# Graph edge attention, node linear attention and an expert feed-forward network

A Trainium2 kernel in raw Bass, and a series of changes to it. Each change is traced through the code, then its result is given.

The kernel runs four phases: node projections with linear attention, edge tables, edge attention, and an expert feed-forward network. The edge phase makes V = 250 visits, each pairing one group of 1024 edges with one tile of 128 nodes; every engine runs its own stream over the same visits. Sync loads into four slots and stores `acc`, the pool engine gathers source rows, and the tensor engine forms the terms of the logits, transposes and segment sums. The vector engine scans for segment maxima and merges partial sums by maximum, and the scalar engine applies exponentials and rescaling. Counting semaphores with one or a fixed number of increments per visit order all of them, and most working buffers have two halves chosen by visit parity.

## The inputs

The reference program's inputs, by name, type and shape:

~~~text
x: float32 [6250, 256]
src: int32 [206250]
dst: int32 [206250]
edge_attr_16: float32 [206250, 16]
edge_attr_4: float32 [206250, 4]
L0_gnn_W_n: float32 [256, 256]
L0_gnn_attn_l: float32 [8, 32, 4]
L0_gnn_attn_r: float32 [8, 32, 4]
L0_gnn_attn_m: float32 [8, 16, 4]
L0_mix_Wqkv: float32 [256, 768]
L0_mix_Wout: float32 [256, 256]
L0_mix_gamma: float32 [256]
L0_ffn_Wr: float32 [256, 8]
L0_ffn_br: float32 [8]
L0_ffn_W1: float32 [8, 256, 256]
L0_ffn_b1: float32 [8, 256]
L0_ffn_g1: float32 [8, 256]
L0_ffn_be1: float32 [8, 256]
L0_ffn_m1: float32 [8, 256]
L0_ffn_v1: float32 [8, 256]
L0_ffn_W2: float32 [8, 256, 256]
L0_ffn_b2: float32 [8, 256]
L0_ffn_g2: float32 [8, 256]
L0_ffn_be2: float32 [8, 256]
L0_ffn_m2: float32 [8, 256]
L0_ffn_v2: float32 [8, 256]
L0_ffn_Wo: float32 [8, 256, 256]
L0_ffn_bo: float32 [8, 256]
~~~

## The kernel

This version passes the check below. Parts that the changes do not touch are left out, as marked.

~~~python
from contextlib import ExitStack
import concourse.bass as bass
from concourse import mybir
F32 = mybir.dt.float32
BF16 = mybir.dt.bfloat16
I32 = mybir.dt.int32
U16 = mybir.dt.uint16
F32R = mybir.dt.float32r
ALU = mybir.AluOpType
ACT = mybir.ActivationFunctionType
AX_X = mybir.AxisListType.X
RMAX = bass.bass_isa.ReduceOp.max
P = 128
N = 6250
NT = -(-N // P)
NP = NT * P
LAST = N - (NT - 1) * P
D = 256
KD = D // P
H = 8
DH = D // H
T = 4
HT = H * T
F = 16
E = 206250
C = 8
GE = C * P
G = -(-E // GE)
EP = G * GE
PAD_DST = 8191
V = G + NT - 1
VK = -(-V // P)
VP = VK * P
ROW = D + HT
HW = DH + 1
SUMS = H * HW + H
SLOTS = 4
EARLY = 6
NEG = -1.0e30
SLOPE = 0.2
THIRD = 1.0 / 3.0
FIRST = 6
LN_EPS = 1e-5
BN_EPS = 1e-3
SCALE = DH ** -0.5
X = 8
EL = EP // P
class Kit:
    def __init__(self, nc, ctx):
        self.nc, self.ctx = nc, ctx
    def sb(self, name, shape, dt=F32):
        return self.ctx.enter_context(self.nc.sbuf_tensor(name, shape, dt))
    def ps(self, name, shape, dt=F32):
        return self.ctx.enter_context(self.nc.psum_tensor(name, shape, dt))
    def sem(self, name):
        return self.ctx.enter_context(self.nc.semaphore(name))
def row_of(t, n=1):
    return bass.ds(t, n)
def settle(eng):
    eng.nop(nofuse=True)
def later(t):
    return not (isinstance(t, int) and t < 2)
def tiles(eng, *stages):
    def step(t, s):
        for body, lag in stages:
            if isinstance(t, int) and not 0 <= t - lag < NT:
                continue
            body(t - lag, (s + lag) % 2)
# ... lines 69 to 75 left out
def phase_nodes(nc, io, scr):
    with ExitStack() as ctx:
# ... lines 78 to 176 left out
        def _(sp):
            loads = [
# ... lines 179 to 181 left out
                (wout[:, :, :], io["Wout"].rearrange("(c p) n -> p c n", p=P)),
                (gamma[:, :], io["gamma"].rearrange("(a n) -> a n", a=1).broadcast_to([P, D])),
            ]
            for dst, src in loads:
                sp.dma_start(dst, src).then_inc(weights_in, 16)
            sp.wait_ge(zeroed, 1)
            for h in range(H):
                rows = slice(DH * (h % 4), DH * (h % 4) + DH)
                for side, name in enumerate(("attn_l", "attn_r")):
                    sp.dma_start(bd[rows, h // 4, HT * side + T * h:HT * side + T * h + T],
                                 io[name][h]).then_inc(blocks_in, 16)
            def load_x(t, s):
                if later(t):
                    sp.wait_ge(xn_ok, t - 1)
                sp.dma_start(xin[:, s, :], io["x"][row_of(t), :, :].rearrange("a p n -> (a p) n")) \
                    .then_inc(x_in[s], 16)
            tiles(sp, (load_x, 0))
            def reload(t, s):
                if later(t):
                    sp.wait_ge(mixf_ok, t - 1)
                sp.dma_start(xre[:, s, :], io["x"][row_of(t), :, :].rearrange("a p n -> (a p) n")) \
                    .then_inc(xre_in[s], 16)
# ... lines 204 to 227 left out
            def store_mix(t, s):
                pool.wait_ge(mixf_ok, t + 1)
                pool.wait_ge(ident_ok, 2)
                pool.dma_start(scr["xmix"][row_of(t), :, :].rearrange("a p n -> (a p) n"),
                               mixf[:, s, :]).then_inc(mix_out[s], 16)
# ... lines 233 to 238 left out
        def _(act):
# ... lines 240 to 243 left out
            def spread(t, s):
                act.wait_ge(var_ok, t + 1)
                act.activation(rstd[:, s, :], mv[:, s, 1:2], ACT.Sqrt, bias=eps[:, 0:1]).then_inc(std, 1)
            def turn(t, s):
                act.wait_ge(xnT_ps, t + 1)
                if later(t):
                    act.wait_ge(proj, t - 1)
                act.copy(xnT[:, s, :, :], ps_tr[s][:, :, :]).then_inc(xnT_ok, 1)
# ... lines 252 to 264 left out
            def exp_kq(t, s):
                act.wait_ge(ksub, t + 1)
                act.activation(kexp[:, s, :], kexp[:, s, :], ACT.Exp).then_inc(kexp_ok, 1)
                q = qtile[:, row_of(t), :].rearrange("p a n -> p (a n)")
                act.wait_ge(qsub, t + 1)
                act.activation(q, q, ACT.Exp).then_inc(qexp, 1)
            tiles(act, (exp_kq, 0))
            def turn_q(t, s):
                act.wait_ge(qT_ps, t + 1)
                if later(t):
                    act.wait_ge(out_mm, t - 1)
                act.copy(qT[:, s, :, :], ps_tr[s][:, :, :]).then_inc(qT_ok, 1)
            def deviate(t, s):
                act.wait_ge(ln_var, t + 1)
                act.activation(rstd[:, s, :], mv[:, s, 1:2], ACT.Sqrt, bias=eps[:, 0:1]).then_inc(ln_std, 1)
            tiles(act, (turn_q, 0), (deviate, 2))
        @block.vector
        def _(dve):
            def measure(t, s):
                dve.wait_ge(x_in[s], (t - s) * 8 + 16)
                dve.bn_stats(st[:, s, :], xin[:, s, :]).then_inc(stats, 1)
                dve.wait_ge(stats, t + 1)
                settle(dve)
                dve.bn_aggr(mv[:, s, :], st[:, s, :]).then_inc(var_ok, 1)
# ... lines 289 to 320 left out
            def shift(t, s):
# ... lines 322 to 328 left out
                dve.wait_ge(qmax_ok, t + 1)
                dve.tensor_tensor(q, q, qmax[:, s, :].unsqueeze(2).broadcast_to([P, H, DH]),
                                  ALU.subtract).then_inc(qsub, 1)
            def sum_q(t, s):
                dve.wait_ge(qexp, t + 1)
                settle(dve)
                dve.tensor_reduce(qsum[:, s, :], qtile[:, row_of(t), :].rearrange("p a (h d) -> p (a h) d", h=H),
                                  AX_X, ALU.add).then_inc(qsum_ok, 1)
                dve.wait_ge(qsum_ok, t + 1)
                dve.reciprocal(qrs[:, row_of(t), :].rearrange("p a h -> p (a h)"), qsum[:, s, :]).then_inc(qrec, 1)
# ... lines 339 to 342 left out
            for c in range(KD):
                for j in range(4):
                    r = slice(DH * j, DH * j + DH)
                    dve.tensor_copy(ctx_sb[r, c, DH * j:DH * j + DH],
                                    ps_ft[c][r, P * c + DH * j:P * c + DH * j + DH]).then_inc(ctx_c, 1)
                dve.reciprocal(rsum[:, c:c + 1], ps_ft[c][:, D:D + 1]).then_inc(rsum_ok, 1)
            dve.wait_ge(ctxT_ps, 1)
# ... lines 350 to 355 left out
            def soften(t, s):
                dve.wait_ge(qrec, NT)
                if later(t):
                    dve.wait_ge(qT_ps, t - 1)
                dve.tensor_tensor(qsm[:, s, :].rearrange("p (h d) -> p h d", h=H),
                                  qtile[:, row_of(t), :].rearrange("p a (h d) -> p (a h) d", h=H),
                                  qrs[:, row_of(t), :].rearrange("p a h -> p (a h)").unsqueeze(2)
                                  .broadcast_to([P, H, DH]), ALU.mult).then_inc(qsm_ok, 1)
            def measure_out(t, s):
                dve.wait_ge(out_mm, t + 1)
                dve.bn_stats(st[:, s, :], ps_v[s][:, 0:D]).then_inc(ln_st, 1)
                dve.wait_ge(ln_st, t + 1)
                settle(dve)
                dve.bn_aggr(mv[:, s, :], st[:, s, :]).then_inc(ln_var, 1)
# ... lines 370 to 394 left out
            def turn(t, s):
                pe.wait_ge(xn_ok, t + 1)
                if later(t):
                    pe.wait_ge(xnT_ok, t - 1)
                for k in range(KD):
                    last = pe.transpose(ps_tr[s][:, k, :], xn[:, s, k * P:k * P + P], ident[:, :])
                last.then_inc(xnT_ps, 1)
# ... lines 402 to 444 left out
            def turn_q(t, s):
                pe.wait_ge(qsm_ok, t + 1)
                if later(t):
                    pe.wait_ge(qT_ok, t - 1)
                for k in range(KD):
                    last = pe.transpose(ps_tr[s][:, k, :], qsm[:, s, k * P:k * P + P], ident[:, :])
                last.then_inc(qT_ps, 1)
# ... lines 452 to 460 left out
def phase_edge_tables(nc, io, scr):
    with ExitStack() as ctx:
# ... lines 463 to 491 left out
        def _(sp):
            for dst, name in ((d_em, "dst_em"), (dn_em, "dst_next_em"), (d_lin, "dst_lin"), (dp_lin, "dst_prev_lin")):
                sp.dma_start(dst[:, :], io[name].rearrange("(p n) -> p n", p=P)).then_inc(loaded, 16)
            sp.dma_start(gf[:, :], io["group_first"].rearrange("(a n) -> a n", a=1).broadcast_to([P, G - 1])) \
                .then_inc(loaded, 16)
            sp.wait_ge(dm_ok, 1)
# ... lines 498 to 514 left out
        def _(pool):
            pool.iota(gidx[:, :], pattern=[[1, G - 1]], base=1, channel_multiplier=0).then_inc(iotas, 1)
            pool.iota(vcol[:, :], pattern=[[P, VK]], base=0, channel_multiplier=1).then_inc(iotas, 1)
        @block.vector
        def _(dve):
# ... lines 520 to 523 left out
            dve.wait_ge(step, 1)
            dve.tensor_scalar(pen[:, :], same[:, :], NEG, None, ALU.mult).then_inc(pen_ok, 1)
            dve.tensor_single_scalar(gt[:, :], gf[:, :], 7, ALU.arith_shift_right).then_inc(step, 1)
            dve.wait_ge(iotas, 2)
# ... lines 528 to 539 left out
def phase_edges(nc, io, scr):
    with ExitStack() as ctx:
# ... lines 542 to 547 left out
        nodeid = sb("nodeid", [P, VP])
        fresh = sb("fresh", [P, VP])
        pcol_i = sb("pcol_i", [P, 1], I32)
        pcol = sb("pcol", [P, 1])
        ident = sb("ident2", [P, P])
        bdm = sb("bdm", [C * F, C * HT])
        idx = sb("idx", [P, SLOTS, C], I32)
        a4 = sb("a4", [P, SLOTS, C * T])
        a16 = sb("a16", [C * F, SLOTS, P])
        dme = sb("dme", [P, SLOTS, C])
        d16r = sb("d16r", [P, SLOTS, GE], U16)
        penr = sb("penr", [H, SLOTS, GE + 1], BF16)
        er3 = sb("er3e", [P, SLOTS, 3 * HT], BF16)
        gat = sb("gat", [P, SLOTS, C, ROW])
        ohT = sb("ohT", [P, 2, GE], BF16)
        identb = sb("identb", [P, P], BF16)
        oh = sb("oh", [P, SLOTS, C, P])
        zm = sb("zm", [P, 2, C * HT])
        lg = sb("lg", [P, 2, C * H])
        e = sb("e", [P, 2, C * H])
        runm = sb("runm", [H, 2, GE])
        dlt = sb("dlt", [P, 2, C * H])
        msg = sb("msg", [P, 2, C, SUMS])
        acc = sb("acc", [P, 2, SUMS])
        absn = sb("absn", [P, 2, H])
        mm = sb("mm", [P, 2, 2, H])
        dd = sb("dd", [P, 2, 2, H])
        sc = sb("sc", [P, 2, 2, H])
        ps_z = [ps(f"ps_z{i}", [P, 512]) for i in range(2)]
        ps_e = ps("ps_e", [P, 1024])
        ps_m = ps("ps_m", [P, 512])
        ps_p = ps_m[:, 2 * C * H:3 * C * H].rearrange("p (c h) -> p c h", h=H)
        ps_o = ps("ps_o", [P, C, P], BF16)
        ps_s = [ps(f"ps_s{i}", [P, 512]) for i in range(2)]
        tables_in = sem("g_tables_in")
        blocks_in = sem("g_blocks_in")
        pool_step = sem("g_pool_step")
        zeroed = sem("g_zeroed")
        pool_ok = sem("g_pool_ok")
        setup = sem("g_setup")
        setup_ok = sem("g_setup_ok")
        in_ = [sem(f"g_in{i}") for i in range(SLOTS)]
        gathered = [sem(f"g_gathered{i}") for i in range(SLOTS)]
        ohT_ok = sem("g_ohT_ok")
        oh_ps = sem("g_oh_ps")
        oh_ok = sem("g_oh_ok")
        z_mm = sem("g_z_mm")
        zm_ok = sem("g_zm_ok")
        lg_ok = sem("g_lg_ok")
        e_ok = sem("g_e_ok")
        eT_ps = sem("g_eT_ps")
        runf_ok = sem("g_runf_ok")
        runm_ok = sem("g_runm_ok")
        m_ps = sem("g_m_ps")
        dlt_ok = sem("g_dlt_ok")
        mend_ok = sem("g_mend_ok")
        p_ok = sem("g_p_ok")
        pw_ok = sem("g_pw_ok")
        msg_ok = sem("g_msg_ok")
        sums = sem("g_sums")
        small = sem("g_small")
        dd_ok = sem("g_dd_ok")
        sc_ok = sem("g_sc_ok")
        max_ok = sem("g_max_ok")
        scaled = sem("g_scaled")
        acc_ok = sem("g_acc_ok")
        acc_out = [sem(f"g_acc_out{i}") for i in range(2)]
        LOADS = 7
        block = ctx.enter_context(nc.Block())
        def visits(eng, step):
            for v in range(FIRST):
                step(v, v % SLOTS)
            with eng.Fori(0, (V - FIRST) // SLOTS - 1) as k:
                for u in range(SLOTS):
                    step(k * SLOTS + (FIRST + u), (FIRST + u) % SLOTS)
            for v in range(V - SLOTS, V):
                step(v, v % SLOTS)
        @block.sync
        def _(sp):
            sp.dma_start(vg[:, :], scr["visit_group"].rearrange("(a n) -> a n", a=1)).then_inc(tables_in, 16)
            sp.dma_start(vt[:, :], scr["visit_tile"].rearrange("(a n) -> a n", a=1)).then_inc(tables_in, 16)
            sp.dma_start(tvb[:, 1:VP + 1], scr["visit_tile_f"].rearrange("(a n) -> a n", a=1)
                         .broadcast_to([P, VP])).then_inc(tables_in, 16)
            sp.wait_ge(zeroed, 1)
            for c in range(C):
# ... lines 633 to 635 left out
            def loads(g, t, s, before):
# ... lines 637 to 640 left out
                sp.dma_start(dme[:, s, :], scr["dm"][row_of(g), :, :].rearrange("a p c -> (a p) c")).then_inc(in_[s], 16)
                sp.dma_start(d16r[:, s, :], scr["dst16"].rearrange("(g n) -> g n", n=GE)[row_of(g), :]
                             .broadcast_to([P, GE])).then_inc(in_[s], 16)
                sp.dma_start(penr[:, s, :], scr["pen"][row_of(g * GE, GE + 1)].rearrange("(a n) -> a n", a=1)
                             .broadcast_to([H, GE + 1])).then_inc(in_[s], 16)
                sp.dma_start(er3[:, s, :], scr["er"][row_of(t), :, :].rearrange("a p c -> (a p) c")).then_inc(in_[s], 16)
            def store(t, v, before):
                before()
                sp.dma_start(scr["acc"][row_of(t), :, :].rearrange("a p c -> (a p) c"),
                             acc[:, v, :]).then_inc(acc_out[v], 16)
            def of_visit(table, v, most):
                return sp.value_load(table[0:1, row_of(v)], min_val=0, max_val=most)
            for v in range(SLOTS):
                loads(of_visit(vg, v, G - 1), of_visit(vt, v, NT - 1), v, lambda: None)
            def step(v, s):
                g = of_visit(vg, v + SLOTS, G - 1)
                t = of_visit(vt, v + SLOTS, NT - 1)
                storing = not (isinstance(v, int) and v < 2)
                if storing:
                    t_before = of_visit(vt, v - 2, NT - 1)
                def slot_free():
                    sp.wait_ge(msg_ok, v + 1)
                    sp.wait_ge(z_mm, v + 1)
                    settle(sp)
                def summed():
                    sp.wait_ge(acc_ok, v - 1)
                    settle(sp)
                    if not (isinstance(v, int) and v == 2):
                        sp.wait_ge(acc_out[(s + 1) % 2], (v - 2 + (0 if s % 2 == 0 else 1)) * 8)
                    settle(sp)
                if storing:
                    store(t_before, s % 2, summed)
                loads(g, t, s, slot_free)
# ... lines 674 to 678 left out
            for v in range(V - SLOTS - 2, V):
                t_now = of_visit(vt, v, NT - 1)
                sp.wait_ge(acc_ok, v + 1)
                sp.wait_ge(acc_out[(v + 1) % 2], 16 * ((v + 1) // 2))
                sp.dma_start(scr["acc"][row_of(t_now), :, :].rearrange("a p c -> (a p) c"),
                             acc[:, v % 2, :]).then_inc(acc_out[v % 2], 16)
            sp.wait_ge(acc_out[0], 16 * (V // 2))
            sp.wait_ge(acc_out[1], 16 * (V // 2))
# ... lines 687 to 691 left out
            pool.wait_ge(pool_step, 1)
            pool.affine_select(out=ident[:, :], in_=ident[:, :], compare_op=ALU.not_equal, fill=1.0,
                               base=0, pattern=[[-1, P]], channel_multiplier=1).then_inc(pool_ok, 1)
            pool.wait_ge(pool_ok, 2)
            pool.tensor_copy(identb[:, :], ident[:, :]).then_inc(pool_ok, 1)
            def gather(v, s):
                pool.wait_ge(in_[s], (v - s) * (4 * LOADS) + 16 * LOADS)
                pool.wait_ge(pool_ok, 3)
                settle(pool)
                for c in range(C):
                    pool.indirect_dma_start(
                        out=gat[:, s, c, :], out_offset=None, in_=scr["table_rows"],
                        in_offset=bass.IndirectOffsetOnAxis(ap=idx[:, s, c:c + 1], axis=0),
                    ).then_inc(gathered[s], 16)
            visits(pool, gather)
        @block.scalar
        def _(act):
            def weights(v, s):
                b = s % 2
                act.wait_ge(dlt_ok, v + 1)
                act.wait_ge(mend_ok, v + 1)
                act.activation(ps_p, dlt[:, b, :].rearrange("p (c h) -> p c h", h=H), ACT.Exp,
                               scale=THIRD).then_inc(pw_ok, 1)
                act.activation(msg[:, b, :, 0:H * HW].rearrange("p c (h w) -> p c h w", w=HW)[:, :, :, DH],
                               dlt[:, b, :].rearrange("p (c h) -> p c h", h=H), ACT.Exp,
                               scale=THIRD).then_inc(p_ok, 1)
            def one_hot(v, s):
                act.wait_ge(oh_ps, v + 1)
                if not (isinstance(v, int) and v < SLOTS):
                    act.wait_ge(sums, v - (SLOTS - 1))
                act.copy(oh[:, s, :, :], ps_o[:, 0:C, :]).then_inc(oh_ok, 1)
            def rescale(v, s):
                b, o = s % 2, (s + 1) % 2
                act.wait_ge(dd_ok, v + 1)
                act.activation(sc[:, b, :, :], dd[:, b, :, :], ACT.Exp, scale=THIRD).then_inc(sc_ok, 1)
                act.wait_ge(sc_ok, v + 1)
                for h in range(H):
                    cols = slice(h * HW, h * HW + HW)
                    act.mul(ps_s[b][:, cols], ps_s[b][:, cols], sc[:, b, 1, h:h + 1]).then_inc(scaled, 1)
                    act.mul(acc[:, b, cols], acc[:, o, cols], sc[:, b, 0, h:h + 1]).then_inc(scaled, 1)
            one_hot(0, 0)
            def step(v, s):
                if not (isinstance(v, int) and v == V - 1):
                    one_hot(v + 1, (s + 1) % SLOTS)
                if not (isinstance(v, int) and v < 2):
                    rescale(v - 2, (s - 2) % SLOTS)
                weights(v, s)
            visits(act, step)
            rescale(V - 2, (V - 2) % SLOTS)
            rescale(V - 1, (V - 1) % SLOTS)
        @block.vector
        def _(dve):
            dve.memset(acc[:, :, :], 0.0).then_inc(setup, 1)
            dve.memset(tvb[:, 0:1], -1.0).then_inc(setup, 1)
            dve.wait_ge(pool_ok, 3)
            dve.wait_ge(tables_in, 48)
            dve.tensor_copy(pcol[:, :], pcol_i[:, :]).then_inc(setup, 1)
            dve.tensor_scalar(tbase[:, :], tvb[:, 1:VP + 1], float(P), None, ALU.mult).then_inc(setup, 1)
            dve.wait_ge(setup, 4)
            dve.tensor_scalar(nodeid[:, :], tbase[:, :], pcol[:, 0:1], None, ALU.add).then_inc(setup, 1)
            dve.tensor_tensor(fresh[:, :], tvb[:, 1:VP + 1], tvb[:, 0:VP], ALU.not_equal).then_inc(setup, 1)
            dve.wait_ge(setup, 6)
            dve.tensor_scalar(fresh[:, :], fresh[:, :], 2.0 * NEG, None, ALU.mult).then_inc(setup_ok, 1)
            dve.wait_ge(setup_ok, 1)
            def select(v, s):
                b = s % 2
                dve.wait_ge(in_[s], (v - s) * (4 * LOADS) + 16 * LOADS)
                if not (isinstance(v, int) and v < 2):
                    dve.wait_ge(oh_ps, v - 1)
                dve.tensor_scalar(ohT[:, b, :], d16r[:, s, :], nodeid[:, row_of(v)], None,
                                  ALU.is_equal).then_inc(ohT_ok, 1)
            select(0, 0)
            select(1, 1)
            def step(v, s):
                number = isinstance(v, int)
                b, o = s % 2, (s + 1) % 2
                merging = not (number and v < 2)
                w, ps_w = v - 2, (s - 2) % SLOTS % 2
                assert ps_w == b
                mrg = ps_s[b][:, 0:H * HW].rearrange("p (h w) -> p h w", w=HW)
                dve.wait_ge(z_mm, v + 1)
                dve.tensor_tensor(
                    zm[:, b, :].rearrange("p (c h t) -> p c h t", c=C, h=H),
                    ps_z[b][:, 0:C * HT].rearrange("p (c h t) -> p c h t", c=C, h=H),
                    a4[:, s, :].rearrange("p (c t) -> p c t", c=C).unsqueeze(2).broadcast_to([P, C, H, T]),
                    ALU.mult).then_inc(zm_ok, 1)
                if merging:
                    dve.wait_ge(sums, w + 1)
                    dve.tensor_scalar(absn[:, b, :], mrg[:, :, DH], 0.5, NEG, ALU.is_lt,
                                      ALU.mult).then_inc(small, 1)
                    dve.tensor_scalar(mm[:, b, 0, :], acc[:, o, H * HW:SUMS], fresh[:, row_of(w)], None,
                                      ALU.add).then_inc(small, 1)
                dve.wait_ge(zm_ok, v + 1)
                dve.tensor_reduce(lg[:, b, :], zm[:, b, :].rearrange("p (q t) -> p q t", t=T),
                                  AX_X, ALU.add).then_inc(lg_ok, 1)
                if merging:
                    dve.wait_ge(small, w * 3 + 2)
                    dve.tensor_tensor(mm[:, b, 1, :], ps_s[b][:, H * HW:SUMS], absn[:, b, :],
                                      ALU.add).then_inc(small, 1)
                dve.wait_ge(lg_ok, v + 1)
                dve.scalar_tensor_tensor(e[:, b, :], lg[:, b, :], SLOPE, lg[:, b, :], ALU.mult,
                                         ALU.max).then_inc(e_ok, 1)
                if merging:
                    dve.wait_ge(small, w * 3 + 3)
                    if not (number and v < 4):
                        dve.wait_ge(acc_out[b], (w - b) * 8)
                    dve.tensor_tensor(acc[:, b, H * HW:SUMS], mm[:, b, 0, :], mm[:, b, 1, :],
                                      ALU.max).then_inc(max_ok, 1)
                if not (number and v == 0):
                    messages(v - 1, (s - 1) % SLOTS)
                if merging:
                    dve.wait_ge(max_ok, w + 1)
                    below_new_maximum(b)
                dve.wait_ge(eT_ps, v + 1)
                if not (number and v < 2):
                    dve.wait_ge(m_ps, v - 1)
                dve.tensor_tensor_scan(ps_e[0:H, 0:GE], penr[:, s, 0:GE], ps_e[0:H, 0:GE], NEG,
                                       ALU.add, ALU.max).then_inc(runf_ok, 1)
                dve.wait_ge(runf_ok, v + 1)
                dve.tensor_tensor_scan(runm[:, b, ::-1], penr[:, s, GE:0:-1], ps_e[0:H, GE - 1::-1], NEG,
                                       ALU.add, ALU.max).then_inc(runm_ok, 1)
                if not (number and v >= V - 2):
                    select(v + 2, (s + 2) % SLOTS)
                dve.wait_ge(m_ps, v + 1)
                if merging:
                    dve.wait_ge(sums, v - 1)
                dve.tensor_tensor(dlt[:, b, :], e[:, b, :], ps_m[:, 0:C * H], ALU.subtract).then_inc(dlt_ok, 1)
                dve.tensor_tensor(msg[:, b, :, H * HW:SUMS],
                                  ps_m[:, 0:C * H].rearrange("p (c h) -> p c h", c=C),
                                  dme[:, s, :].unsqueeze(2).broadcast_to([P, C, H]),
                                  ALU.mult).then_inc(mend_ok, 1)
                if merging:
                    join(w, s)
            def messages(v, s):
                dve.wait_ge(pw_ok, v + 1)
                dve.wait_ge(gathered[s], (v - s) * (4 * C) + 16 * C)
                m4 = msg[:, s % 2, :, 0:H * HW].rearrange("p c (h w) -> p c h w", w=HW)
                dve.tensor_tensor(m4[:, :, :, 0:DH],
                                  gat[:, s, :, 0:D].rearrange("p c (h d) -> p c h d", h=H),
                                  ps_p.unsqueeze(3).broadcast_to([P, C, H, DH]),
                                  ALU.mult).then_inc(msg_ok, 1)
            def below_new_maximum(b):
                dve.tensor_tensor(dd[:, b, :, :], mm[:, b, :, :],
                                  acc[:, b, H * HW:SUMS].unsqueeze(1).broadcast_to([P, 2, H]),
                                  ALU.subtract).then_inc(dd_ok, 1)
            def join(v, s):
                b = s % 2
                dve.wait_ge(scaled, v * (2 * H) + 2 * H)
                dve.tensor_tensor(acc[:, b, 0:H * HW], acc[:, b, 0:H * HW], ps_s[b][:, 0:H * HW],
                                  ALU.add).then_inc(acc_ok, 1)
            def merge_alone(v, s):
                b, o = s % 2, (s + 1) % 2
                dve.wait_ge(sums, v + 1)
                dve.tensor_scalar(absn[:, b, :], ps_s[b][:, 0:H * HW].rearrange("p (h w) -> p h w", w=HW)[:, :, DH],
                                  0.5, NEG, ALU.is_lt, ALU.mult).then_inc(small, 1)
                dve.tensor_scalar(mm[:, b, 0, :], acc[:, o, H * HW:SUMS], fresh[:, row_of(v)], None,
                                  ALU.add).then_inc(small, 1)
                dve.wait_ge(small, v * 3 + 2)
                dve.tensor_tensor(mm[:, b, 1, :], ps_s[b][:, H * HW:SUMS], absn[:, b, :],
                                  ALU.add).then_inc(small, 1)
                dve.wait_ge(small, v * 3 + 3)
                dve.wait_ge(acc_out[b], (v - b) * 8)
                dve.tensor_tensor(acc[:, b, H * HW:SUMS], mm[:, b, 0, :], mm[:, b, 1, :], ALU.max).then_inc(max_ok, 1)
                dve.wait_ge(max_ok, v + 1)
                below_new_maximum(b)
                join(v, s)
            visits(dve, step)
            messages(V - 1, (V - 1) % SLOTS)
            merge_alone(V - 2, (V - 2) % SLOTS)
            merge_alone(V - 1, (V - 1) % SLOTS)
        @block.tensor
        def _(pe):
# ... lines 864 to 872 left out
                pe.wait_ge(ohT_ok, v + 1)
                for c in range(C):
                    for part in range(3):
                        pe.matmul(ps_z[b][:, c * HT:(c + 1) * HT], ohT[:, b, c * P:(c + 1) * P],
                                  er3[:, s, part * HT:(part + 1) * HT], start=False,
                                  stop=False, skip_group_check=True)
                if not (isinstance(v, int) and v < 1):
                    pe.wait_ge(oh_ok, v)
                settle(pe)
                for c in range(C):
                    last = pe.transpose(ps_o[:, c, :], ohT[:, b, c * P:(c + 1) * P], identb[:, :])
                last.then_inc(oh_ps, 1)
            def source_terms(v, s):
                pe.wait_ge(gathered[s], (v - s) * (4 * C) + 16 * C)
                pe.matmul(ps_z[s % 2][:, 0:C * HT].rearrange("p (c n) -> p c n", c=C), ident[:, :],
                          gat[:, s, :, D:ROW], start=False, stop=True, skip_group_check=True).then_inc(z_mm, 1)
            def turn_logits(v, s):
                b = s % 2
                pe.wait_ge(e_ok, v + 1)
                if not (isinstance(v, int) and v < 1):
                    pe.wait_ge(runm_ok, v)
                for c in range(C):
                    last = pe.transpose(ps_e[0:H, c * P:(c + 1) * P], e[:, b, c * H:(c + 1) * H], ident[:, :])
                last.then_inc(eT_ps, 1)
            def turn_maxima(v, s):
                b = s % 2
                pe.wait_ge(runm_ok, v + 1)
                if not (isinstance(v, int) and v < 1):
                    pe.wait_ge(mend_ok, v)
                settle(pe)
                for c in range(C):
                    last = pe.transpose(ps_m[:, c * H:(c + 1) * H], runm[0:H, b, c * P:(c + 1) * P],
                                        ident[0:H, 0:H])
                last.then_inc(m_ps, 1)
            def segment_sums(v, s, chunks):
                b = s % 2
                if chunks[0] == 0:
                    pe.wait_ge(msg_ok, v + 1)
                    pe.wait_ge(p_ok, v + 1)
                    pe.wait_ge(mend_ok, v + 1)
                    pe.wait_ge(oh_ok, v + 1)
                    if not (isinstance(v, int) and v < 2):
                        pe.wait_ge(acc_ok, v - 1)
                for c in chunks:
                    last = pe.matmul(ps_s[b][:, 0:SUMS], oh[:, s, c, :], msg[:, b, c, :],
                                     start=(c == 0), stop=(c == C - 1), skip_group_check=True)
                if c == C - 1:
                    last.then_inc(sums, 1)
            edge_terms(0, 0)
            source_terms(0, 0)
            def step(v, s):
                more = not (isinstance(v, int) and v == V - 1)
                if more:
                    edge_terms(v + 1, (s + 1) % SLOTS)
                turn_logits(v, s)
                if not (isinstance(v, int) and v == 0):
                    segment_sums(v - 1, (s - 1) % SLOTS, range(0, EARLY))
                turn_maxima(v, s)
                if more:
                    source_terms(v + 1, (s + 1) % SLOTS)
                if not (isinstance(v, int) and v == 0):
                    segment_sums(v - 1, (s - 1) % SLOTS, range(EARLY, C))
            visits(pe, step)
            segment_sums(V - 1, (V - 1) % SLOTS, range(C))
def phase_ffn(nc, io, scr):
    B = 4
    NB = -(-NT // B)
    with ExitStack() as ctx:
# ... lines 941 to 948 left out
        bn = sb("bn", [P, 10, X * KD])
        sc = sb("fsc", [P, 2, X * KD])
        sh = sb("fsh", [P, 2, X * KD])
        ident = sb("ident3", [P, P])
# ... lines 953 to 1027 left out
        def halves(n):
            return -(-n // 2)
        FULL = NT // B
# ... lines 1031 to 1058 left out
        def _(sp):
            sp.dma_start(bn[:, :, :], io["bn"].rearrange("p (k n) -> p k n", k=10)).then_inc(bn_in, 16)
            sp.dma_start(wr[:, :, :], io["Wr"].rearrange("(c p) n -> p c n", p=P)).then_inc(weights_in, 16)
            sp.dma_start(brb[:, :], io["br"].rearrange("(a n) -> a n", a=1).broadcast_to([P, X])).then_inc(weights_in, 16)
            sp.dma_start(bo[:, :], io["bo"]).then_inc(weights_in, 16)
            def load(b, n):
                if not (isinstance(b, int) and b == 0):
                    sp.wait_ge(x2_ok, b)
                sp.dma_start(am[:, 0:n, :], scr["acc"][row_of(b * B, n), :, :].rearrange("a p c -> p a c")).then_inc(in_, 16)
                sp.dma_start(xm[:, 0:n, :], scr["xmix"][row_of(b * B, n), :, :].rearrange("a p c -> p a c")).then_inc(in_, 16)
            def load_weights(x):
                if x >= 2:
                    sp.wait_ge(w_parts, 3 * (x - 1))
                for i, name in enumerate(("W1", "W2", "Wo")):
                    sp.dma_start(w_raw[:, x % 2, i, :, :],
                                 io[name][x].rearrange("(c p) n -> p c n", p=P)).then_inc(w_in[x % 2], 16)
# ... lines 1075 to 1108 left out
        def _(act):
            act.wait_ge(bn_in, 16)
            act.wait_ge(pool_ok, 3)
            for layer in range(2):
                act.activation(sc[:, layer, :], bn[:, 5 * layer + 4, :], ACT.Sqrt, bias=eps[:, 1:2]).then_inc(bn_sd, 1)
            act.wait_ge(bn_ok, 2)
            def prepare(b, s, n, x):
# ... lines 1116 to 1121 left out
                elif x == 5:
                    act.wait_ge(ls_ok, b + 1)
                    act.activation(lo[:, 0:n, :], lo[:, 0:n, :], ACT.Exp).then_inc(le_ok, 1)
            def relu(b, n, x, layer, hid, raw):
                for m in range(KD):
                    act.activation(hid[:, m, 0:n * P], ps_h[2 * layer + m][:, 0:n * P], ACT.Relu,
                                   bias=sh[:, layer, x * KD + m:x * KD + m + 1],
                                   scale=sc[:, layer, x * KD + m:x * KD + m + 1]).then_inc(raw, 1)
            def up(b, s, n, x):
                act.wait_ge(h1_ps, b * X + (x + 1))
                if not (isinstance(b, int) and b == 0 and x == 0):
                    act.wait_ge(h1_ok, b * X + x)
                relu(b, n, x, 0, h1, h1_raw)
            def middle(b, s, n, x):
                act.wait_ge(h2_ps, b * X + (x + 1))
                if not (isinstance(b, int) and b == 0 and x == 0):
                    act.wait_ge(h2_ok, b * X + x)
                relu(b, n, x, 1, h2, h2_raw)
            blocks(act, prepare, up, middle, lambda b, s, n, x: None)
        @block.vector
        def _(dve):
            dve.wait_ge(bn_sd, 2)
            dve.reciprocal(sc[:, :, :], sc[:, :, :]).then_inc(bn_step, 1)
            for layer in range(2):
                dve.tensor_tensor(sh[:, layer, :], bn[:, 5 * layer, :], bn[:, 5 * layer + 3, :],
                                  ALU.subtract).then_inc(bn_step, 1)
            dve.wait_ge(bn_step, 3)
            for layer in range(2):
                dve.tensor_tensor(sc[:, layer, :], sc[:, layer, :], bn[:, 5 * layer + 1, :], ALU.mult).then_inc(bn_step, 1)
            dve.wait_ge(bn_step, 5)
            dve.tensor_tensor(sh[:, :, :], sh[:, :, :], sc[:, :, :], ALU.mult).then_inc(bn_step, 1)
            dve.wait_ge(bn_step, 6)
            for layer in range(2):
                dve.tensor_tensor(sh[:, layer, :], sh[:, layer, :], bn[:, 5 * layer + 2, :], ALU.add).then_inc(bn_ok, 1)
            dve.wait_ge(weights_in, 16 * 3)
            def split(hi, lo, whole, top, of, parts):
                dve.tensor_copy(hi, whole).then_inc(top, 1)
                dve.wait_ge(top, of)
                dve.tensor_tensor(lo, whole, hi.bitcast(F32), ALU.subtract).then_inc(parts, 1)
            def split_weights(x):
                dve.wait_ge(w_in[x % 2], 48 * (x // 2 + 1))
                for i in range(3):
                    split(w_hi[i][:, x, :, :], w_lo[i][:, x, :, :], w_raw[:, x % 2, i, :, :], w_top, 3 * x + i + 1, w_parts)
            def prepare(b, s, n, x):
                heads = am[:, 0:n, 0:H * HW].rearrange("p a (h w) -> p a h w", w=HW)
                if x == 0:
                    dve.wait_ge(in_, b * 32 + 32)
                    dve.tensor_scalar(rs[:, 0:n, :], heads[:, :, :, DH], 1e-30, None, ALU.max).then_inc(r0, 1)
                    dve.wait_ge(r0, b + 1)
                    dve.reciprocal(rs[:, 0:n, :], rs[:, 0:n, :]).then_inc(r1, 1)
                    dve.wait_ge(r1, b + 1)
                    for a in range(n):
                        dve.tensor_tensor(x2[:, s, a, :].rearrange("p (h d) -> p h d", h=H), heads[:, a, :, 0:DH],
                                          rs[:, a, :].unsqueeze(2).broadcast_to([P, H, DH]), ALU.mult).then_inc(v_ok, 1)
                    dve.wait_ge(v_ok, b * B + n)
                    dve.tensor_tensor(x2[:, s, 0:n, :], x2[:, s, 0:n, :], xm[:, 0:n, :], ALU.add).then_inc(x2_ok, 1)
# ... lines 1178 to 1195 left out
                elif x == 4:
                    dve.wait_ge(rt_ps, b + 1)
                    dve.tensor_tensor(lo[:, 0:n, :], ps_t[:, 0, 0:n * X].rearrange("p (a x) -> p a x", x=X),
                                      brb[:, :].unsqueeze(1).broadcast_to([P, n, X]), ALU.add).then_inc(lo_ok, 1)
                    dve.wait_ge(lo_ok, b + 1)
                    dve.tensor_reduce(lm[:, 0:n], lo[:, 0:n, :], AX_X, ALU.max).then_inc(lm_ok, 1)
                    dve.wait_ge(lm_ok, b + 1)
                    dve.tensor_tensor(lo[:, 0:n, :], lo[:, 0:n, :], lm[:, 0:n].unsqueeze(2).broadcast_to([P, n, X]),
                                      ALU.subtract).then_inc(ls_ok, 1)
                    split(xnT_hi[:, s, :, 0:n * P], xnT_lo[:, s, :, 0:n * P], xnT[:, :, 0:n * P], xnT_top, b + 1, xnT_parts)
                elif x == 5:
# ... lines 1207 to 1210 left out
                    dve.wait_ge(lrec_ok, b + 1)
                    dve.tensor_tensor(w[:, s, 0:n, :], lo[:, 0:n, :], lm[:, 0:n].unsqueeze(2).broadcast_to([P, n, X]),
                                      ALU.mult).then_inc(w_ok, 1)
                elif x == 6:
# ... lines 1215 to 1221 left out
            def up(b, s, n, x):
                dve.wait_ge(h1_raw, b * (2 * X) + (2 * x + 2))
                if not (isinstance(b, int) and b == 0 and x < 2):
                    dve.wait_ge(h2_ps, b * X + (x - 1))
                split(h1_hi[:, x % 2, :, 0:n * P], h1_lo[:, x % 2, :, 0:n * P], h1[:, :, 0:n * P],
                      h1_top, b * X + (x + 1), h1_ok)
# ... lines 1228 to 1251 left out
        def _(pe):
# ... lines 1253 to 1281 left out
            def in_parts(out, a_hi, a_lo, b_hi, b_lo, start, stop):
                pe.matmul(out, a_hi, b_hi, start=start, stop=False)
                pe.matmul(out, a_hi, b_lo, start=False, stop=False)
                return pe.matmul(out, a_lo, b_hi, start=False, stop=stop)
            def layer(done, src_hi, src_lo, i, x, n):
                for m in range(KD):
                    for k in range(KD):
                        cols = slice(m * P, (m + 1) * P)
                        last = in_parts(ps_h[2 * i + m][:, 0:n * P], w_hi[i][:, x, k, cols], w_lo[i][:, x, k, cols],
                                        src_hi[:, k, 0:n * P], src_lo[:, k, 0:n * P], k == 0, k == KD - 1)
                last.then_inc(done, 1)
            def up(b, s, n, x):
                if isinstance(b, int) and b == 0:
                    pe.wait_ge(w_parts, 3 * x + 1)
                if not (isinstance(b, int) and b == 0 and x == 0):
                    pe.wait_ge(h1_raw, b * (2 * X) + 2 * x)
                pe.wait_ge(xnT_parts, b + 1)
                layer(h1_ps, xnT_hi[:, s, :, :], xnT_lo[:, s, :, :], 0, x, n)
# ... lines 1300 to 1322 left out
INPUTS = {
    "x": ((NT, P, D), F32), "W_n": ((D, D), F32), "W_nT": ((D, D), F32),
    "attn_l": ((H, DH, T), F32), "attn_r": ((H, DH, T), F32), "attn_m": ((H, F, T), F32),
    "Wqkv": ((D, 3 * D), F32), "Wout": ((D, D), F32), "gamma": ((D,), F32),
    "src": ((G, P, C), I32), "a4": ((G, P, C * T), F32), "a16": ((G, C * F, P), F32),
# ... lines 1328 to 1332 left out
SCRATCH = {
    "table": ((NT, P, ROW), F32), "er": ((NT, P, 3 * HT), BF16), "xmix": ((NT, P, D), F32),
    "dm": ((G, P, C), F32), "dst16": ((EP,), U16), "pen": ((EP + 1,), BF16),
    "visit_group": ((VP,), I32), "visit_tile": ((VP,), I32), "visit_tile_f": ((VP,), F32),
    "acc": ((NT, P, SUMS), F32),
}
def build(nc):
    io = {n: nc.dram_tensor(f"in_{n}", s, dt, kind="ExternalInput").ap() for n, (s, dt) in INPUTS.items()}
    io["out"] = nc.dram_tensor("out", (N, D), F32, kind="ExternalOutput").ap()
    scr = {n: nc.dram_tensor(f"scratch_{n}", s, dt).ap() for n, (s, dt) in SCRATCH.items()}
    scr["table_rows"] = scr["table"].rearrange("t p c -> (t p) c")
    phase_nodes(nc, io, scr)
    phase_edge_tables(nc, io, scr)
    phase_edges(nc, io, scr)
    phase_ffn(nc, io, scr)
def lay_out(i):
    import numpy as np
    def edges(a, fill=0):
        a = np.asarray(a)
        out = np.full((EP,) + a.shape[1:], fill, a.dtype)
        out[:E] = a
        return out
    def edge_major(a):
        return a.reshape(G, C, P).transpose(0, 2, 1)
    dst = edges(i["dst"], PAD_DST)
    following = np.full(EP, -1, dst.dtype)
    following[:-1] = dst[1:]
    following[GE - 1::GE] = -1
    before = np.full(EP, -1, dst.dtype)
    before[1:] = dst[:-1]
# ... lines 1363 to 1367 left out
    laid = {
# ... lines 1369 to 1372 left out
        "dst_em": edge_major(dst).reshape(-1), "dst_next_em": edge_major(following).reshape(-1),
        "dst_lin": dst, "dst_prev_lin": before, "group_first": dst[GE::GE], "bn": bn.reshape(P, 10 * X * KD),
    }
    for n in ("W_n", "attn_l", "attn_r", "attn_m"):
# ... lines 1377 to 1382 left out
def kernel(**inputs):
    import concourse.bacc as bacc
    from concourse.bass_utils import run_bass_kernel_spmd
    nc = bacc.Bacc("TRN2", target_bir_lowering=False, num_devices=1)
    build(nc)
    r = run_bass_kernel_spmd(nc, [lay_out(inputs)], core_ids=[0])
    return r.results[0]["out"]
~~~

## The check

Each version is built for the chip and then run in the instruction-level simulator with its race detector on. The run must end, and the outputs must be finite and agree with the reference within bounds. A version can fail by a data race (a PSUM bank conflict among them), a semaphore race, a deadlock, NaN or inf, wrong values, a read of memory that it has not written, or a refusal by the build. The simulator fills memory that was never written with NaN and refuses most reads of bytes that still belong to an earlier tile.

## Change 1, to the kernel above

~~~diff
--- before.py
+++ after.py
@@ -565,6 +565,7 @@
         zm = sb("zm", [P, 2, C * HT])
         lg = sb("lg", [P, 2, C * H])
         e = sb("e", [P, 2, C * H])
+        runf = sb("runf", [H, 2, GE])
         runm = sb("runm", [H, 2, GE])
         dlt = sb("dlt", [P, 2, C * H])
         msg = sb("msg", [P, 2, C, SUMS])
@@ -573,6 +574,7 @@
         mm = sb("mm", [P, 2, 2, H])
         dd = sb("dd", [P, 2, 2, H])
         sc = sb("sc", [P, 2, 2, H])
+        tmp = sb("tmp", [P, 2, H * HW])
         ps_z = [ps(f"ps_z{i}", [P, 512]) for i in range(2)]
         ps_e = ps("ps_e", [P, 1024])
         ps_m = ps("ps_m", [P, 512])
@@ -709,9 +711,6 @@
             def weights(v, s):
                 b = s % 2
                 act.wait_ge(dlt_ok, v + 1)
-                act.wait_ge(mend_ok, v + 1)
-                act.activation(ps_p, dlt[:, b, :].rearrange("p (c h) -> p c h", h=H), ACT.Exp,
-                               scale=THIRD).then_inc(pw_ok, 1)
                 act.activation(msg[:, b, :, 0:H * HW].rearrange("p c (h w) -> p c h w", w=HW)[:, :, :, DH],
                                dlt[:, b, :].rearrange("p (c h) -> p c h", h=H), ACT.Exp,
                                scale=THIRD).then_inc(p_ok, 1)
@@ -727,7 +726,7 @@
                 act.wait_ge(sc_ok, v + 1)
                 for h in range(H):
                     cols = slice(h * HW, h * HW + HW)
-                    act.mul(ps_s[b][:, cols], ps_s[b][:, cols], sc[:, b, 1, h:h + 1]).then_inc(scaled, 1)
+                    act.mul(tmp[:, b, cols], ps_s[b][:, cols], sc[:, b, 1, h:h + 1]).then_inc(scaled, 1)
                     act.mul(acc[:, b, cols], acc[:, o, cols], sc[:, b, 0, h:h + 1]).then_inc(scaled, 1)
             one_hot(0, 0)
             def step(v, s):
@@ -805,10 +804,10 @@
                 dve.wait_ge(eT_ps, v + 1)
                 if not (number and v < 2):
                     dve.wait_ge(m_ps, v - 1)
-                dve.tensor_tensor_scan(ps_e[0:H, 0:GE], penr[:, s, 0:GE], ps_e[0:H, 0:GE], NEG,
+                dve.tensor_tensor_scan(runf[:, b, :], penr[:, s, 0:GE], ps_e[0:H, 0:GE], NEG,
                                        ALU.add, ALU.max).then_inc(runf_ok, 1)
                 dve.wait_ge(runf_ok, v + 1)
-                dve.tensor_tensor_scan(runm[:, b, ::-1], penr[:, s, GE:0:-1], ps_e[0:H, GE - 1::-1], NEG,
+                dve.tensor_tensor_scan(runm[:, b, ::-1], penr[:, s, GE:0:-1], runf[:, b, ::-1], NEG,
                                        ALU.add, ALU.max).then_inc(runm_ok, 1)
                 if not (number and v >= V - 2):
                     select(v + 2, (s + 2) % SLOTS)
@@ -823,12 +822,12 @@
                 if merging:
                     join(w, s)
             def messages(v, s):
-                dve.wait_ge(pw_ok, v + 1)
+                dve.wait_ge(p_ok, v + 1)
                 dve.wait_ge(gathered[s], (v - s) * (4 * C) + 16 * C)
                 m4 = msg[:, s % 2, :, 0:H * HW].rearrange("p c (h w) -> p c h w", w=HW)
                 dve.tensor_tensor(m4[:, :, :, 0:DH],
                                   gat[:, s, :, 0:D].rearrange("p c (h d) -> p c h d", h=H),
-                                  ps_p.unsqueeze(3).broadcast_to([P, C, H, DH]),
+                                  m4[:, :, :, DH:HW].broadcast_to([P, C, H, DH]),
                                   ALU.mult).then_inc(msg_ok, 1)
             def below_new_maximum(b):
                 dve.tensor_tensor(dd[:, b, :, :], mm[:, b, :, :],
@@ -837,7 +836,7 @@
             def join(v, s):
                 b = s % 2
                 dve.wait_ge(scaled, v * (2 * H) + 2 * H)
-                dve.tensor_tensor(acc[:, b, 0:H * HW], acc[:, b, 0:H * HW], ps_s[b][:, 0:H * HW],
+                dve.tensor_tensor(acc[:, b, 0:H * HW], acc[:, b, 0:H * HW], tmp[:, b, :],
                                   ALU.add).then_inc(acc_ok, 1)
             def merge_alone(v, s):
                 b, o = s % 2, (s + 1) % 2
@@ -890,7 +889,7 @@
                 b = s % 2
                 pe.wait_ge(e_ok, v + 1)
                 if not (isinstance(v, int) and v < 1):
-                    pe.wait_ge(runm_ok, v)
+                    pe.wait_ge(runf_ok, v)
                 for c in range(C):
                     last = pe.transpose(ps_e[0:H, c * P:(c + 1) * P], e[:, b, c * H:(c + 1) * H], ident[:, :])
                 last.then_inc(eT_ps, 1)
@@ -908,7 +907,6 @@
                 b = s % 2
                 if chunks[0] == 0:
                     pe.wait_ge(msg_ok, v + 1)
-                    pe.wait_ge(p_ok, v + 1)
                     pe.wait_ge(mend_ok, v + 1)
                     pe.wait_ge(oh_ok, v + 1)
                     if not (isinstance(v, int) and v < 2):
~~~

This change puts the forward scan in `runf`, the rescaled sums in `tmp`, lets `messages` take its weights from `msg`, and drops or replaces the matching waits on `pw_ok`, `mend_ok`, `p_ok` and `runm_ok`. Two things are to be checked: whether `ps_e` has no reader left once `runf_ok` lets `turn_logits` overwrite it, and whether `msg_ok` alone orders `segment_sums` after the weight column's write.

`turn_logits` writes `ps_e` with 8 transposes per visit, and the forward scan reads it into `runf[:, b, :]`. The backward scan takes `runf[:, b, ::-1]` from SBUF. `runf_ok` rises once per visit, on the forward scan, so `pe.wait_ge(runf_ok, v)` passes once visits 0 to v - 1 have been scanned. Their only read of `ps_e` is over, and the overwrite meets no reader.

`weights` writes column 32 of each head's 33 in `msg` and raises `p_ok`. `messages` waits `dve.wait_ge(p_ok, v + 1)`, multiplies by that column and raises `msg_ok`, so `pe.wait_ge(msg_ok, v + 1)` stands behind the column's write through two semaphores. `weights` no longer touches `ps_m`, and the instruction raising `mend_ok` writes `msg` columns 264 to 271, past the last weight column 263, so `weights` needs no `mend_ok` wait.

`join` of visit v - 2 was the last reader of `tmp` half `b`. `segment_sums` of visit v waits for it at `acc_ok` v - 1, and `rescale` follows through `sums` and `dd_ok`.

Verdict: it passes the check.

Result: the version passed the check.

## Change 2, to the kernel above

~~~diff
--- before.py
+++ after.py
@@ -823,7 +823,7 @@
                 if merging:
                     join(w, s)
             def messages(v, s):
-                dve.wait_ge(pw_ok, v + 1)
+                dve.wait_ge(p_ok, v + 1)
                 dve.wait_ge(gathered[s], (v - s) * (4 * C) + 16 * C)
                 m4 = msg[:, s % 2, :, 0:H * HW].rearrange("p c (h w) -> p c h w", w=HW)
                 dve.tensor_tensor(m4[:, :, :, 0:DH],
~~~

This change makes `messages` wait on `p_ok`, raised by the second activation in `weights`, instead of `pw_ok`, raised by the first. Two things are to be checked: whether `p_ok` at `v + 1` also guarantees that the first activation's write to `ps_p` has landed, and whether `ps_p` keeps that visit's weights until `messages` has read them.

`weights` issues two activations with no wait between them: the first writes `ps_p` and raises `pw_ok`, the second writes the weight column of `msg` and raises `p_ok`. Each semaphore rises once per visit. The Trainium skill's PSUM page states that the ScalarE and VectorE queues are strict FIFO and that an increment attached to an engine instruction fires on its completion. The first stands ahead of the second in that queue, so count v + 1 of `p_ok` finds the first activation of visit v finished too.

`ps_p` is columns 128 to 191 of `ps_m`, one copy for all visits. Its next write is the first activation of visit v + 1, which waits `dlt_ok` at v + 2. In vector `step` v + 1, `messages` for visit v stands ahead of the subtraction raising that count, so the read is over. `turn_maxima` of visit v + 1 writes columns 0 to 63 of the same bank, and it waits `runm_ok` at v + 2, raised by a scan also queued behind `messages`. The weights stay whole until they are read.

Verdict: it passes the check.

Result: the version passed the check.

## Change 3, on top of change 1

~~~diff
--- before.py
+++ after.py
@@ -578,7 +578,6 @@
         ps_z = [ps(f"ps_z{i}", [P, 512]) for i in range(2)]
         ps_e = ps("ps_e", [P, 1024])
         ps_m = ps("ps_m", [P, 512])
-        ps_p = ps_m[:, 2 * C * H:3 * C * H].rearrange("p (c h) -> p c h", h=H)
         ps_o = ps("ps_o", [P, C, P], BF16)
         ps_s = [ps(f"ps_s{i}", [P, 512]) for i in range(2)]
         tables_in = sem("g_tables_in")
@@ -768,6 +767,8 @@
                 w, ps_w = v - 2, (s - 2) % SLOTS % 2
                 assert ps_w == b
                 mrg = ps_s[b][:, 0:H * HW].rearrange("p (h w) -> p h w", w=HW)
+                if not (number and v == 0):
+                    messages(v - 1, (s - 1) % SLOTS)
                 dve.wait_ge(z_mm, v + 1)
                 dve.tensor_tensor(
                     zm[:, b, :].rearrange("p (c h t) -> p c h t", c=C, h=H),
@@ -796,8 +797,6 @@
                         dve.wait_ge(acc_out[b], (w - b) * 8)
                     dve.tensor_tensor(acc[:, b, H * HW:SUMS], mm[:, b, 0, :], mm[:, b, 1, :],
                                       ALU.max).then_inc(max_ok, 1)
-                if not (number and v == 0):
-                    messages(v - 1, (s - 1) % SLOTS)
                 if merging:
                     dve.wait_ge(max_ok, w + 1)
                     below_new_maximum(b)
~~~

This change deletes the `ps_p` view and moves the call of `messages` for the previous visit to the start of the vector engine's `step`, before the `z_mm` wait. Two things are to be checked: whether the `p_ok` and `gathered` counts `messages` awaits are reached without vector work now queued behind it, and whether `segment_sums` has finished reading the `msg` half that `messages` overwrites.

`messages` at the head of `step` v serves visit v - 1 and waits `p_ok` at v. `weights` of visit v - 1 raises it after `dlt_ok` v, from vector `step` v - 1. Ahead of it on the scalar queue, `rescale` of visit v - 3 needs `dd_ok` v - 2, also from `step` v - 1, and `one_hot` of visit v needs `sums` v - 3, which `step` v - 1 has passed, and `oh_ps` v + 1. `edge_terms` raises `oh_ps` ahead of `source_terms`, whose `z_mm` v + 1 the version it starts from awaited first in `step` v, so no vector work of `step` v feeds it. The `gathered` count is the one `source_terms` of visit v - 1 awaited before `z_mm` v, which `step` v - 1 has passed.

The overwritten `msg` half was last read by `segment_sums` of visit v - 3. Before its subtraction, vector `step` v - 1 waits `sums` at v - 2, raised by that visit's last matmul. Visits 0 and 1 have no earlier reader.

`weights` writes `msg` and `messages` reads `m4[:, :, :, DH:HW]`, so the deleted `ps_p` has neither writer nor reader.

Verdict: it passes the check.

Result: the version passed the check.
